# A change to a kernel

A Trainium2 kernel in raw Bass. Each change is traced through the code before it is run; then its result is given, and at the end why.

## The inputs

From the reference program:

~~~python
kernel_name = 'mk_macaron_d2_jaxref_r8_b60e42'
~~~

The reference program's inputs, by name, type and shape:

~~~text
L0_attn_x: float32 [16, 256, 128]
L0_attn_w_qkv: float32 [6, 128, 384]
L0_attn_w_out: float32 [6, 128, 128]
L0_attn_b_out: float32 [6, 128]
L0_attn_gamma: float32 [6, 128]
L0_attn_beta: float32 [6, 128]
L0_ffn_gate_w: float32 [8, 128]
L0_ffn_w_gate: float32 [8, 64, 128]
L0_ffn_w_up: float32 [8, 64, 128]
L0_ffn_w_down: float32 [8, 128, 64]
L1_attn_W_in: float32 [128, 512]
L1_attn_conv_k: float32 [4, 1, 256]
L1_attn_conv_b: float32 [256]
L1_attn_W_xproj: float32 [256, 48]
L1_attn_W_dt: float32 [16, 256]
L1_attn_b_dt: float32 [256]
L1_attn_A_log: float32 [256, 16]
L1_attn_D: float32 [256]
L1_attn_W_out: float32 [256, 128]
L1_ffn_wqkv: float32 [2, 128, 1536]
L1_ffn_q_scale: float32 [2, 64]
L1_ffn_k_scale: float32 [2, 64]
L1_ffn_wo: float32 [2, 512, 128]
L1_ffn_ln_g: float32 [2, 128]
L1_ffn_ln_b: float32 [2, 128]
L1_ffn_w1: float32 [2, 128, 682]
L1_ffn_b1: float32 [2, 682]
L1_ffn_w2: float32 [2, 341, 128]
L1_ffn_b2: float32 [2, 128]
~~~

## The kernel

This version passes the check below. Parts that the changes do not touch are left out, as marked.

~~~python
from contextlib import ExitStack
import numpy as np
import concourse.bass as bass
from concourse import mybir
FP32 = mybir.dt.float32
BF16 = mybir.dt.bfloat16
ALU = mybir.AluOpType
ACT = mybir.ActivationFunctionType
AX = mybir.AxisListType
P = 128
SEQS, SEQ_LEN, DIM = 16, 256, 128
TOKENS = SEQS * SEQ_LEN
TILES = TOKENS // P
# ... lines 14 to 21 left out
    def sem(self, name):
        if name not in self.sems:
            self.sems[name] = self.stack.enter_context(self.nc.semaphore(name))
        return self.sems[name]
# ... lines 26 to 32 left out
def load_stage(k):
    nc, dram = k.nc, k.dram
    k.psum = k.stack.enter_context(nc.psum_tensor("psum", [P, 8, 512], FP32))
    k.x = k.sbuf("x", [P, TILES, DIM])
    k.y = k.sbuf("y", [P, TILES, DIM])
    k.ident = k.sbuf("ident", [P, P])
# ... lines 39 to 48 left out
    with nc.Block() as block:
        @block.sync
        def _(sp):
# ... lines 52 to 54 left out
            sp.dma_start(k.ident[:], dram["ident"]).then_inc(k.loaded, 16)
# ... lines 56 to 64 left out
def settle(eng, sem, value):
    eng.wait_ge(sem, value)
    eng.nop(nofuse=True)
# ... lines 68 to 79 left out
def norm_statistics(k, dve, b, t, tile):
    nc = k.nc
    for j in range(b.tiles):
        last = nc.vector.bn_stats(b.stats[:, j, :], tile(j))
# ... lines 84 to 86 left out
        last = nc.vector.bn_aggr(b.mv[:, j, :], b.stats[:, j, :])
    last.then_inc(b.mean_done, 1)
    dve.wait_ge(b.mean_done, t + 1)
    nc.vector.tensor_scalar(b.var_eps[:], b.mv[:, :, 1], EPS, None, ALU.add).then_inc(b.var_ready, 1)
# ... lines 91 to 96 left out
        last = k.nc.vector.tensor_scalar(out(j), tile(j), b.mv[:, j, 0:1], b.rstd[:, j:j + 1],
                                         ALU.subtract, ALU.mult)
    last.then_inc(*done)
def moe_stage(k, name):
    nc, psum, x = k.nc, k.psum, k.x
    wg, wu, wd = k.const["moe_wg"], k.const["moe_wu"], k.const["moe_wd"]
    gate_w, sel, rank = k.const["moe_gate"], k.const["moe_sel"], k.const["moe_rank"]
    GT = 4
    GROUPS = TILES // GT
    W = GT * P
    C = MOE_CHUNKS
    with ExitStack() as mem:
        def sb(n, shape, dtype=FP32):
            return k.sbuf(f"{name}_{n}", shape, dtype, mem)
# ... lines 111 to 115 left out
        hT = sb("hT", [P, 2, W])
# ... lines 117 to 119 left out
        first = sb("first", [P, 2, GT])
# ... lines 121 to 133 left out
        hT_ready = k.sem(f"moe_hT_ready")
# ... lines 135 to 144 left out
        front = k.sem(f"moe_front_steps")
        FRONT = 6
        su_ready = k.sem(f"moe_su_ready")
        def bank(u):
# ... lines 149 to 154 left out
        def run(eng, work):
            work(eng, None, None, 0, 0)
            with eng.Fori(0, GROUPS // 2 - 1) as i:
                work(eng, 2 * i, 0, 2 * i + 1, 1)
                work(eng, 2 * i + 1, 1, 2 * i + 2, 0)
            work(eng, GROUPS - 2, 0, GROUPS - 1, 1)
            work(eng, GROUPS - 1, 1, None, None)
# ... lines 162 to 166 left out
        def gate(pe, t, u):
            pe.wait_ge(hT_ready, t + 1)
# ... lines 169 to 193 left out
        def pe_work(pe, t, u, n, un):
# ... lines 195 to 208 left out
        def row_statistics(dve, t, u):
            for j in range(GT):
                last = nc.vector.bn_stats(stats[:, u, j, :], x[:, bass.ts(GT * t + j, 1), :])
            last.then_inc(front, 1)
# ... lines 213 to 215 left out
            last.then_inc(front, 1)
            dve.wait_ge(front, FRONT * t + 2)
            nc.vector.tensor_scalar(var_eps[:, u, :], mv[:, u, :, 1], EPS, None, ALU.add).then_inc(var_ready, 1)
# ... lines 219 to 224 left out
        def choose(dve, t, u):
# ... lines 226 to 229 left out
            nc.vector.tensor_tensor(is_top[:, u], logits,
                                    top[:, u, :].unsqueeze(2).broadcast_to([P, GT, EXPERTS]),
                                    ALU.is_equal).then_inc(front, 1)
            dve.wait_ge(front, FRONT * t + 3)
            nc.vector.tensor_tensor(ranked[:, u], is_top[:, u], rank[:], ALU.mult).then_inc(front, 1)
            dve.wait_ge(front, FRONT * t + 4)
            nc.vector.tensor_reduce(first[:, u, :], ranked[:, u], AX.X, ALU.max).then_inc(front, 1)
            dve.wait_ge(front, FRONT * t + 5)
# ... lines 238 to 240 left out
            nc.vector.tensor_scalar(rw[:, u, :], tanh[:, u, :], 0.5, 0.5, ALU.mult, ALU.add).then_inc(front, 1)
            dve.wait_ge(front, FRONT * t + 6)
# ... lines 243 to 245 left out
        def hidden(dve, t, u, c):
            s = c % 2
            dve.wait_ge(silu_ready, C * t + c + 1)
            nc.vector.tensor_tensor(su[:, s, :], silu[:, s, :], slot(s, 1), ALU.mult).then_inc(su_ready, 1)
            dve.wait_ge(su_ready, C * t + c + 1)
            nc.vector.tensor_tensor(hid[:, s, :], su[:, s, :], slot(s, 2), ALU.mult).then_inc(hid_ready, 1)
        def dve_work(dve, t, u, n, un):
# ... lines 253 to 265 left out
        def act_work(act, t, u, n, un):
            for c in range(C):
# ... lines 268 to 270 left out
                if n is not None and c == 1:
                    act.wait_ge(hT_in_psum, n + 1)
                    nc.scalar.activation(hT[:, un, :], bank(un), ACT.Copy).then_inc(hT_ready, 1)
                if n is not None and c == 2:
                    act.wait_ge(top_ready, n + 1)
                    nc.scalar.activation(tanh[:, un, :], top[:, un, :], ACT.Tanh, scale=0.5).then_inc(tanh_ready, 1)
            if n is not None:
                act.wait_ge(hsT_in_psum, n + 1)
                nc.scalar.activation(hsT[:, un, :], bank(un), ACT.Copy)
                nc.scalar.activation(maskT[:, un, :], mask_bank[0:EXPERTS, :], ACT.Copy).then_inc(hsT_ready, 1)
        def pool_work(pool, t, u, n, un):
# ... lines 282 to 298 left out
def linear_attention_stage(k, name="lin"):
    nc, psum, x, y = k.nc, k.psum, k.x, k.y
    S = 4
    GROUPS = SEQS // S
    T = SEQ_LEN // P
    gamma, beta, bias = k.const["lin_gamma"], k.const["lin_beta"], k.const["lin_bias"]
    w_dram = k.dram["lin_w"]
    with ExitStack() as mem:
        def sb(n, shape):
            return k.sbuf(f"{name}_{n}", shape, FP32, mem)
        w = sb("w", [P, 2, 4 * P])
        h = sb("h", [P, S * T, P])
        hT = sb("hT", [P, S, SEQ_LEN])
# ... lines 312 to 327 left out
        hT_ready = k.sem(f"{name}_hT_ready")
# ... lines 329 to 340 left out
        out_in_psum = k.sem(f"{name}_out_in_psum")
# ... lines 342 to 353 left out
        def run(eng, work, front):
            def layer(l, p, last):
                with eng.Fori(0, GROUPS - 1) as g:
                    work(eng, l, p, g, (l, g + 1))
                work(eng, l, p, GROUPS - 1, None if last else (l + 1, 0))
            front(eng, 0, 0)
            with eng.Fori(0, LAYERS // 2 - 1) as i:
                layer(2 * i, 0, False)
                layer(2 * i + 1, 1, False)
            layer(LAYERS - 2, 0, False)
            layer(LAYERS - 1, 1, True)
        def unit(l, g, s):
            return SEQS * l + S * g + s
        def pe_front(pe, l, g):
            for s in range(S):
                if s == 0:
                    pe.wait_ge(h_ready, GROUPS * l + g + 1)
                for j in range(T):
                    last = nc.tensor.transpose(tr_ps(s)[:, j * P:(j + 1) * P], h[:, T * s + j, :], k.ident[:])
                last.then_inc(hT_in_psum, 1)
        def pe_work(pe, l, p, g, nxt):
            for s in range(S):
                if s == 0:
                    pe.wait_ge(w_loaded[p], 8 * (l - p) + 16)
                pe.wait_ge(hT_ready, unit(l, g, s) + 1)
# ... lines 379 to 402 left out
            for s in range(S):
# ... lines 404 to 407 left out
                last.then_inc(out_in_psum, 1)
# ... lines 409 to 412 left out
        def dve_front(dve, l, g):
# ... lines 414 to 416 left out
        def dve_work(dve, l, p, g, nxt):
# ... lines 418 to 425 left out
            for s in range(S):
# ... lines 427 to 429 left out
                for j in range(T):
                    last = nc.vector.tensor_scalar(expq[:, s, j, :], tr_ps(s)[:, j * P:(j + 1) * P],
                                                   inv[:, s, 1 + j:2 + j], None, ALU.mult)
                last.then_inc(expq_ready, 1)
            for s in range(S):
                dve.wait_ge(MT_in_psum, unit(l, g, s) + 1)
                nc.vector.tensor_scalar(MT[:, s, :], MT_ps(s), inv[:, s, 0:1], None, ALU.mult).then_inc(MT_ready, 1)
            if nxt is not None:
                dve_front(dve, *nxt)
            for s in range(S):
                dve.wait_ge(out_in_psum, unit(l, g, s) + 1)
                dve.wait_ge(bias_added, unit(l, g, s) + 1)
                rows = y[:, bass.ts(S * g + s, T), :]
                nc.vector.tensor_tensor(rows, out_ps(s).rearrange("p (j f) -> p j f", f=DIM), rows,
                                        ALU.add).then_inc(y_ready, 1)
        def act_front(act, l, g):
            for s in range(S):
                settle(act, hT_in_psum, unit(l, g, s) + 1)
                nc.scalar.activation(hT[:, s, :], tr_ps(s), ACT.Identity, bias=beta[:, bass.ts(l, 1)],
                                     scale=gamma[:, bass.ts(l, 1)]).then_inc(hT_ready, 1)
        def act_work(act, l, p, g, nxt):
            for s in range(S):
                act.wait_ge(max_ready, unit(l, g, s) + 1)
                nc.scalar.activation(expq_T[:, s, :], q_ps(s), ACT.Exp, bias=neg_max[:, s, 0:1],
                                     accum_out=sums[:, s, 0:1])
                for j in range(T):
                    last = nc.scalar.activation(expk[:, s, j, :], k_ps(s)[:, j * P:(j + 1) * P], ACT.Exp,
                                                bias=neg_max[:, s, 1 + j:2 + j], accum_out=sums[:, s, 1 + j:2 + j])
                last.then_inc(exp_ready, 1)
            for s in range(S):
                act.wait_ge(G_in_psum, unit(l, g, s) + 1)
                nc.scalar.activation(G[:, s, :], G_ps(s), ACT.Copy).then_inc(G_ready, 1)
            for s in range(S):
                act.wait_ge(F_in_psum, unit(l, g, s) + 1)
                nc.scalar.activation(F[:, s, :], F_ps(s), ACT.Copy).then_inc(F_ready, 1)
            if nxt is not None:
                act_front(act, *nxt)
        def pool_front(pool, l, g):
            norm_rstd(k, pool, inner, GROUPS * l + g)
            pool.wait_ge(h_ready, GROUPS * l + g + 1)
            for s in range(S):
                rows = y[:, bass.ts(S * g + s, T), :]
                nc.gpsimd.tensor_tensor(rows, rows, bias[:, bass.ts(l, 1), :].broadcast_to([P, T, DIM]),
                                        ALU.add).then_inc(bias_added, 1)
        def pool_work(pool, l, p, g, nxt):
            if nxt is not None:
                pool_front(pool, *nxt)
        with nc.Block() as block:
            @block.sync
            def _(sp):
                for p in range(2):
                    sp.dma_start(w[:, p, :], w_dram[p]).then_inc(w_loaded[p], 16)
                with sp.Fori(0, LAYERS // 2 - 1) as i:
                    for p in range(2):
                        sp.wait_ge(out_in_psum, SEQS * (2 * i + p + 1))
                        sp.dma_start(w[:, p, :], w_dram[bass.ts(2 * i + p + 2, 1)].rearrange("a p n -> p (a n)"))\
                          .then_inc(w_loaded[p], 16)
            @block.tensor
            def _(pe):
                run(pe, pe_work, pe_front)
            @block.vector
            def _(dve):
                with dve.Fori(0, GROUPS) as g:
                    norm_statistics(k, dve, outer, g, lambda j: x[:, bass.ts(S * T * g + j, 1), :])
                    norm_apply(k, dve, outer, g, lambda j: y_tile(g, j),
                               lambda j: x[:, bass.ts(S * T * g + j, 1), :], (y_ready, S))
                run(dve, dve_work, dve_front)
                dve.wait_ge(y_ready, SEQS * (LAYERS + 1))
                with dve.Fori(0, GROUPS) as g:
                    rows = bass.ts(g, S * T)
                    nc.vector.tensor_tensor(x[:, rows, :], x[:, rows, :], y[:, rows, :], ALU.add)
            @block.scalar
            def _(act):
                run(act, act_work, act_front)
            @block.gpsimd
            def _(pool):
                with pool.Fori(0, GROUPS) as g:
                    norm_rstd(k, pool, outer, g)
                run(pool, pool_work, pool_front)
SSM_INNER, SSM_STATE, SSM_RANK, SSM_TAPS = 256, 16, 16, 4
def state_space_stage(k, name="ssm"):
    nc, psum, x = k.nc, k.psum, k.x
    GT = 4
    GROUPS = TILES // GT
    W = GT * P
    GS = W // SEQ_LEN
# ... lines 516 to 521 stand in the diff
    with ExitStack() as mem:
        def sb(n, shape, dtype=FP32):
            return k.sbuf(f"{name}_{n}", shape, dtype, mem)
        A = sb("A", [P, C, N])
        h = sb("h", [P, GT, P])
        hT = sb("hT", [P, W])
        padded = sb("padded", [P, C, GS, PAD + SEQ_LEN])
        conv = sb("conv", [P, C, GS, SEQ_LEN])
        u_act = sb("u_act", [P, 2, C, W])
        z_act = sb("z_act", [P, 2, C, W])
        bc = sb("bc", [P, 2, W], BF16)
# ... lines 533 to 553 stand in the diff
        hT_ready = k.sem(f"{name}_hT_ready")
        xin_in_psum = k.sem(f"{name}_xin_in_psum")
        xin_ready = k.sem(f"{name}_xin_ready")
        z_in_psum = k.sem(f"{name}_z_in_psum")
        conv_steps = k.sem(f"{name}_conv_steps")
        u_ready = k.sem(f"{name}_u_ready")
        xdbl_in_psum = k.sem(f"{name}_xdbl_in_psum")
        split_steps = k.sem(f"{name}_split_steps")
        bc_ready = k.sem(f"{name}_bc_ready")
        dt_in_psum = k.sem(f"{name}_dt_in_psum")
        soft_steps = k.sem(f"{name}_soft_steps")
        soft_ready = k.sem(f"{name}_soft_ready")
        dt_ready = k.sem(f"{name}_dt_ready")
        dtu_ready = k.sem(f"{name}_dtu_ready")
        rows_in_psum = k.sem(f"{name}_rows_in_psum")
        decay_ready = k.sem(f"{name}_decay_ready")
        c_ready = k.sem(f"{name}_c_ready")
# ... lines 571 to 577 stand in the diff
        x_done = k.sem(f"{name}_x_done")
        def b_bank(n): return psum[:, n % 2, :]
# ... lines 580 to 588 stand in the diff
                work(eng, 2 * i, 0, 2 * i + 1, 2 * i - 1)
# ... lines 590 to 605 stand in the diff
            if n == 5:
                pe.wait_ge(xin_ready, t + 1)
                for c, bank in enumerate((FA, FB)):
                    last = nc.tensor.matmul(bank, w_in[:, (C + c) * P:(C + c + 1) * P], hT[:], start=True, stop=True)
                last.then_inc(z_in_psum, 1)
            if n == 9:
                pe.wait_ge(u_ready, t + 1)
                for c in range(C):
                    last = nc.tensor.matmul(FA, w_x[:, c, :], u_act[:, u, c, :], start=(c == 0), stop=(c == C - 1))
                last.then_inc(xdbl_in_psum, 1)
            if n == 11:
                pe.wait_ge(bc_ready, t + 1)
                for c, bank in enumerate((FA, FB)):
                    last = nc.tensor.matmul(bank, w_dt[:, c * P:(c + 1) * P], dt_low[:], start=True, stop=True)
                last.then_inc(dt_in_psum, 1)
# ... lines 621 to 653 stand in the diff
                norm_statistics(k, dve, norm, t, tile)
            if n == 3:
                norm_apply(k, dve, norm, t, lambda j: h[:, j:j + 1, :], tile, (h_ready, 1))
            if 5 <= n < 5 + SSM_TAPS:
                tap = n - 5
                if tap == 0:
                    dve.wait_ge(xin_ready, t + 1)
                for c in range(C):
                    src = padded[:, c, :, tap:tap + SEQ_LEN]
                    if tap == 0:
                        nc.vector.tensor_scalar(conv[:, c], src, taps[:, c, 0:1], conv_b[:, c:c + 1],
                                                ALU.mult, ALU.add).then_inc(conv_steps, 1)
                    else:
                        dve.wait_ge(conv_steps, C * SSM_TAPS * t + C * (tap - 1) + c + 1)
                        nc.vector.scalar_tensor_tensor(conv[:, c], src, taps[:, c, tap:tap + 1], conv[:, c],
                                                       ALU.mult, ALU.add).then_inc(conv_steps, 1)
            if n == 10:
                dve.wait_ge(xdbl_in_psum, t + 1)
                nc.vector.tensor_copy(high[64:P, :], FA[64:P, :]).then_inc(split_steps, 1)
                nc.vector.tensor_copy(dt_low[:], FA[0:SSM_RANK, :])
                nc.vector.tensor_copy(bc[0:64, u, :], FA[0:64, :])
                dve.wait_ge(split_steps, 3 * t + 1)
                nc.vector.tensor_tensor(rest[64:P, :], FA[64:P, :], high[64:P, :], ALU.subtract).then_inc(split_steps, 1)
                dve.wait_ge(split_steps, 3 * t + 2)
                nc.vector.tensor_copy(high[96:P, :], rest[96:P, :]).then_inc(split_steps, 1)
                nc.vector.tensor_copy(bc[64:96, u, :], rest[64:96, :])
                dve.wait_ge(split_steps, 3 * t + 3)
# ... lines 681 to 726 stand in the diff
                    last = nc.scalar.activation(padded[:, c, :, PAD:PAD + SEQ_LEN],
                                                bank.rearrange("p (q l) -> p q l", l=SEQ_LEN), ACT.Copy)
                last.then_inc(xin_ready, 1)
            if n == 8:
                act.wait_ge(z_in_psum, t + 1)
                for c, bank in enumerate((FA, FB)):
                    nc.scalar.activation(z_act[:, u, c, :], bank, ACT.Silu)
                act.wait_ge(conv_steps, C * SSM_TAPS * (t + 1))
                nc.scalar.activation(u_act[:, u], conv[:].rearrange("p c q l -> p c (q l)"), ACT.Silu).then_inc(u_ready, 1)
            if n == 11:
# ... lines 737 to 758 stand in the diff
            if n == 2:
# ... lines 760 to 793 stand in the diff
MASKED = -1e30
def local_attention_stage(k, name):
    nc, psum, x, y = k.nc, k.psum, k.x, k.y
    T = SEQ_LEN // P
    LAYERS = k.dram["loc_wa"].shape[0]
    HP = HEADS // 2
    HALF = HP // 2
    STEPS = 4
    QK = 2 * INNER
    GT = 4
    FGROUPS = TILES // GT
    GS = GT // T
    cos, sin, scale, scale_swapped = (k.const[f"loc_{n}"] for n in ("cos", "sin", "scale", "scale_swapped"))
    mask, ident_bf = k.const["loc_mask"], k.const["loc_ident"]
    ln_g, ln_b, b1, b2 = (k.const[f"loc_{n}"] for n in ("lng", "lnb", "b1", "b2"))
    with ExitStack() as mem:
        def sb(n, shape, dtype=FP32):
            return k.sbuf(f"{name}_{n}", shape, dtype, mem)
        rows_a = sb("rows_a", [P, 2, T, DIM])
        rows_f = sb("rows_f", [P, 2, GT, DIM])
        wa = sb("wa", [P, 3 * INNER + HP * DIM])
        w_qkv, w_o = wa[:, 0:3 * INNER], wa[:, 3 * INNER:].rearrange("p (c n) -> p c n", n=DIM)
        wf = sb("wf", [P, 2 * HID_CHUNKS * P + HID_CHUNKS * DIM])
        w_1 = wf[:, 0:2 * HID_CHUNKS * P].rearrange("p (c n) -> p c n", n=P)
        w_2 = wf[:, 2 * HID_CHUNKS * P:].rearrange("p (c n) -> p c n", n=DIM)
        rot_cos = sb("rot_cos", [P, LAYERS * T, 2, HEAD_DIM])
        rot_sin = sb("rot_sin", [P, LAYERS * T, 2, HEAD_DIM])
        hT = sb("hT", [P, SEQ_LEN])
        raw = sb("raw", [P, T, QK])
        square = sb("square", [P, T, QK])
        ss = sb("ss", [P, T, 2 * HEADS])
        ss_guard = sb("ss_guard", [P, T, 2 * HEADS])
        inv_norm = sb("inv_norm", [P, T, 2 * HEADS])
        by_sin = sb("by_sin", [P, T, QK])
        qk = sb("qk", [P, T, QK])
        qT = sb("qT", [P, 2, HP, SEQ_LEN])
        kT = sb("kT", [P, 2, HP, SEQ_LEN])
# ... lines 831 to 837 left out
        oT = sb("oT", [P, HP, SEQ_LEN])
# ... lines 839 to 844 left out
        def sem(n):
            return k.sem(f"loc_{n}")
# ... lines 847 to 850 left out
        hT_in_psum, hT_ready = sem("hT_in_psum"), sem("hT_ready")
# ... lines 852 to 863 left out
        QK_BANKS = psum[:, 0:2, :]
        V_BANK = psum[:, 2, :]
        HT = psum[:, 3, 0:SEQ_LEN]
        ATTN = psum[:, 3, SEQ_LEN:2 * SEQ_LEN]
        PT_BANK = psum[:, 6, :]
        OT_BANK = psum[:, 7, :]
        def score_bank(e):
            return psum[:, 4 + e, :]
        def run_attention(eng, l, work, first):
            first(eng, l)
            with eng.Fori(0, SEQS // 2 - 1) as i:
                work(eng, l, 2 * i, 0, 2 * i + 1, 2 * i + 2, i + 1)
                work(eng, l, 2 * i + 1, 1, 2 * i + 2, 2 * i + 3, i + 1)
            work(eng, l, SEQS - 2, 0, SEQS - 1, None, None)
            work(eng, l, SEQS - 1, 1, None, None, None)
        def seq(l, t):
# ... lines 880 to 882 left out
        def transpose_rows(pe, l, t, u, pair):
            pe.wait_ge(sh_for_attn[u], 48 * (SEQS // 2 * l + pair + 1))
            for j in range(T):
                last = nc.tensor.transpose(HT[:, j * P:(j + 1) * P], rows_a[:, u, j, :], k.ident[:])
            last.then_inc(hT_in_psum, 1)
        def project_qk(pe, l, t, j):
            i = T * seq(l, t) + j
            if j == 0:
                pe.wait_ge(hT_ready, seq(l, t) + 1)
# ... lines 892 to 898 left out
        def project_v(pe, l, t, j):
            pe.wait_ge(v_ready, START + T * seq(l, t) + j)
# ... lines 901 to 914 left out
        def scores(pe, l, t, u, half):
            if half == 0:
                pe.wait_ge(qkT_ready, START + 2 * T * (seq(l, t) + 1))
            else:
                pe.wait_ge(shifted_ready, STEPS * seq(l, t) + 2)
# ... lines 920 to 922 left out
            for c in range(HALF):
                for w in range(SEQ_LEN // WINDOW):
                    rows = slice(WINDOW * (w % 2), WINDOW * (w % 2) + WINDOW)
# ... lines 926 to 938 left out
        def transpose_prob(pe, l, t, a):
            pe.wait_ge(prob_ready, STEPS * seq(l, t) + a + 1)
# ... lines 941 to 943 left out
        def weighted(pe, l, t, u, a):
            half, e = a // 2, a % 2
            if a == 0:
                pe.wait_ge(v_ready, START + T * (seq(l, t) + 1))
            if e == 0:
                pe.wait_ge(oT_ready, START + 2 * seq(l, t) + half)
            pe.wait_ge(prob_T_ready, STEPS * seq(l, t) + a + 1)
# ... lines 951 to 960 left out
        def attention_out(pe, l, t, after):
            pe.wait_ge(oT_ready, START + 2 * seq(l, t) + 2)
            if after is not None:
                pe.wait_ge(hT_ready, seq(l, after) + 1)
# ... lines 965 to 969 left out
        def pe_first(pe, l):
            transpose_rows(pe, l, 0, 0, 0)
            for j in range(T):
                project_qk(pe, l, 0, j)
                project_v(pe, l, 0, j)
            transpose_rows(pe, l, 1, 1, 0)
            for j in range(T):
                for b in range(2):
                    transpose_qk(pe, l, 0, j, b)
        def pe_attention(pe, l, t, u, nxt, after, pair):
# ... lines 980 to 990 left out
            if after is not None:
                pe.wait_ge(y_for_ffn, START + seq(l, t))
# ... lines 993 to 1013 left out
        def head_squares(dve, l, t, j):
            i = T * seq(l, t) + j
            dve.wait_ge(square_ready, i + 1)
            nc.vector.tensor_reduce(ss[:, j], by_head(square[:, j]), AX.X, ALU.add).then_inc(ss_ready, 1)
            dve.wait_ge(ss_ready, i + 1)
            nc.vector.tensor_scalar(ss_guard[:, j], ss[:, j], 1e-24, None, ALU.max).then_inc(guard_ready, 1)
        def times_cos(dve, l, t, j):
            dve.wait_ge(raw_ready, START + T * seq(l, t) + j + 1)
            nc.vector.tensor_tensor(heads(qk[:, j]), heads(raw[:, j]), table(rot_cos, l, j), ALU.mult)\
              .then_inc(by_cos_ready, 1)
        def rotated(dve, l, t, j):
# ... lines 1025 to 1027 left out
            nc.vector.tensor_tensor(qk[:, j], qk[:, j], by_sin[:, j], ALU.add).then_inc(sum_ready, 1)
        def unit_norm(dve, l, t, j):
# ... lines 1030 to 1032 left out
            nc.vector.tensor_tensor(by_head(qk[:, j]), by_head(qk[:, j]),
                                    inv_norm[:, j].unsqueeze(2).broadcast_to([P, 2 * HEADS, HEAD_DIM]),
                                    ALU.mult).then_inc(rot_ready, 1)
        def by_row(ap):
            return ap.rearrange("p (g c) -> p g c", c=P)
        def minus_top(dve, l, t, a):
            bank = by_row(score_bank(a % 2))
            dve.wait_ge(scores_in_psum, 2 * seq(l, t) + a // 2 + 1)
            nc.vector.tensor_reduce(top[:, a, :], bank, AX.X, ALU.max).then_inc(top_ready, 1)
            dve.wait_ge(top_ready, STEPS * seq(l, t) + a + 1)
            nc.vector.tensor_tensor(by_row(prob[:, a]), bank, top[:, a, :].unsqueeze(2).broadcast_to([P, STEPS, P]),
                                    ALU.subtract).then_inc(shifted_ready, 1)
        def row_totals(dve, l, t, a):
            idx = STEPS * seq(l, t) + a
            dve.wait_ge(exp_ready, idx + 1)
            nc.vector.tensor_reduce(total[:, a, :], by_row(prob[:, a]), AX.X, ALU.add).then_inc(total_ready, 1)
            dve.wait_ge(total_ready, idx + 1)
            nc.vector.reciprocal(inv_total[:, a, :], total[:, a, :]).then_inc(inv_total_ready, 1)
        def dve_first(dve, l):
            for j in range(T):
                times_cos(dve, l, 0, j)
                head_squares(dve, l, 0, j)
            for j in range(T):
                rotated(dve, l, 0, j)
                unit_norm(dve, l, 0, j)
        def dve_attention(dve, l, t, u, nxt, after, pair):
# ... lines 1059 to 1074 left out
            dve.wait_ge(attn_in_psum, START + seq(l, t) + 1)
            rows = y[:, bass.ts(t, T), :]
            nc.vector.tensor_tensor(rows, ATTN.rearrange("p (j f) -> p j f", f=DIM), rows,
                                    ALU.add).then_inc(y_for_ffn, 1)
        def copy_hT(act, l, t):
            act.wait_ge(hT_in_psum, seq(l, t) + 1 + FREE)
            nc.scalar.activation(hT[:], HT, ACT.Copy).then_inc(hT_ready, 1)
        def copy_qk(act, l, t, j):
            i = T * seq(l, t) + j
            act.wait_ge(qk_in_psum, i + 1)
            nc.scalar.activation(raw[:, j], QK_BANKS.rearrange("p b n -> p (b n)"), ACT.Copy).then_inc(raw_ready, 1)
        def square_qk(act, l, t, j):
            act.wait_ge(raw_ready, START + T * seq(l, t) + j + 1)
            nc.scalar.activation(square[:, j], raw[:, j], ACT.Square).then_inc(square_ready, 1)
        def copy_v(act, l, t, u, j):
            act.wait_ge(v_in_psum, T * seq(l, t) + j + 1)
            half = slice(64, P) if j == 0 else slice(0, 64)
            nc.scalar.activation(v_mid[half, u, :], V_BANK[half, :], ACT.Copy)
            nc.scalar.activation(v[:, u, j, :], V_BANK, ACT.Copy).then_inc(v_ready, 1)
        def copy_qkT(act, l, t, u, j, b):
            act.wait_ge(qkT_in_psum, 2 * (T * seq(l, t) + j) + b + 1)
            dst = (qT, kT)[b]
            nc.scalar.activation(dst[:, u, :, j * P:(j + 1) * P],
                                 QK_BANKS[:, b, :].rearrange("p (c n) -> p c n", n=P), ACT.Copy).then_inc(qkT_ready, 1)
        def exponential(act, l, t, a):
            act.wait_ge(shifted_ready, STEPS * seq(l, t) + a + 1)
            nc.scalar.activation(prob[:, a], prob[:, a], ACT.Exp).then_inc(exp_ready, 1)
        def copy_prob_T(act, l, t, a):
            act.wait_ge(prob_T_in_psum, STEPS * seq(l, t) + a + 1)
            nc.scalar.activation(prob_T[:, a % 2, :], PT_BANK, ACT.Copy).then_inc(prob_T_ready, 1)
        def copy_oT(act, l, t, half):
            act.wait_ge(oT_in_psum, STEPS * seq(l, t) + 2 * half + 2)
            nc.scalar.activation(oT[:, HALF * half:HALF * (half + 1), :],
                                 OT_BANK.rearrange("p (c n) -> p c n", n=SEQ_LEN), ACT.Copy).then_inc(oT_ready, 1)
        def act_first(act, l):
            copy_hT(act, l, 0)
            for j in range(T):
                copy_qk(act, l, 0, j)
                square_qk(act, l, 0, j)
                copy_v(act, l, 0, 0, j)
            copy_hT(act, l, 1)
            for j in range(T):
                for b in range(2):
                    copy_qkT(act, l, 0, 0, j, b)
# ... lines 1119 to 1151 left out
        def times_sin(pool, l, t, j):
# ... lines 1153 to 1157 left out
            nc.gpsimd.tensor_tensor(heads(by_sin[:, j])[:, :, :, hi], heads(raw[:, j])[:, :, :, lo],
                                    table(rot_sin, l, j, hi), ALU.mult).then_inc(by_sin_ready, 1)
        def divide(pool, l, t, a):
            pool.wait_ge(inv_total_ready, STEPS * seq(l, t) + a + 1)
            nc.gpsimd.tensor_tensor(by_row(prob[:, a]), by_row(prob[:, a]),
                                    inv_total[:, a, :].unsqueeze(2).broadcast_to([P, STEPS, P]),
                                    ALU.mult).then_inc(prob_ready, 1)
# ... lines 1165 to 1182 left out
        C = HID_CHUNKS
        def group(l, g):
# ... lines 1185 to 1192 left out
        def pe_ffn(pe, l, g, u, n, un, pair):
# ... lines 1194 to 1196 left out
            def down(c):
                pe.wait_ge(hid_ready, C * group(l, g) + c + 1)
                if c == 0:
                    pe.wait_ge(y_for_attn, SEQS + GS * group(l, g))
# ... lines 1201 to 1205 left out
            if g is not None:
                pe.wait_ge(fhT_ready, group(l, g) + 1)
# ... lines 1208 to 1212 left out
            if n is not None:
                pe.wait_ge(fh_ready, group(l, n) + 1 + FREE)
# ... lines 1215 to 1219 left out
        def dve_ffn(dve, l, g, u, n, un, pair):
            def hidden(c):
                idx = C * group(l, g) + c
                dve.wait_ge(gelu_ready, idx + 1)
                nc.vector.scalar_tensor_tensor(hid[:, c, :], a_bank(c), b1[:, bass.ts(2 * C * l + c, 1)],
                                               gelu[:, c, :], ALU.add, ALU.mult).then_inc(hid_ready, 1)
# ... lines 1226 to 1233 left out
            if g is not None:
                hidden(1)
                hidden(2)
                dve.wait_ge(ffn_in_psum, START + group(l, g) + 1)
                dve.wait_ge(bias_added, group(l, g) + 1)
                rows = y[:, bass.ts(g, GT), :]
                nc.vector.tensor_tensor(rows, F_OUT.rearrange("p (j f) -> p j f", f=DIM), rows,
                                        ALU.add).then_inc(y_for_attn, GS)
        def act_ffn(act, l, g, u, n, un, pair):
            def gate(c):
                settle(act, up_done, C * group(l, g) + c + 1)
                nc.scalar.activation(gelu[:, c, :], g_bank(c), ACT.Gelu,
                                     bias=b1[:, bass.ts(2 * C * l + C + c, 1)]).then_inc(gelu_ready, 1)
# ... lines 1247 to 1249 left out
            if n is not None:
                settle(act, fhT_in_psum, group(l, n) + 1)
                nc.scalar.activation(fhT[:, un, :], F_HT, ACT.Identity, bias=ln_b[:, bass.ts(l, 1)],
                                     scale=ln_g[:, bass.ts(l, 1)]).then_inc(fhT_ready, 1)
            if g is not None:
                gate(2)
        def pool_ffn(pool, l, g, u, n, un, pair):
            if n is not None:
                norm_rstd(k, pool, inner, group(l, n))
                settle(pool, sh_for_ffn[un], 48 * (FGROUPS // 2 * l + pair + 1))
                rows = y[:, bass.ts(n, GT), :]
                nc.gpsimd.tensor_tensor(rows, rows, b2[:, bass.ts(l, 1), :].broadcast_to([P, GT, DIM]),
                                        ALU.add).then_inc(bias_added, 1)
        def shift_rows(sp, dst, tile, n, done):
# ... lines 1264 to 1266 left out
            sp.dma_start(dst[1:P, :, H:DIM], src[0:P - 1, :, H:DIM]).then_inc(done, 16)
            sp.dma_start(dst[0:1, 1::2, H:DIM], src[P - 1:P, 0::2, H:DIM]).then_inc(done, 16)
        with nc.Block() as block:
            @block.sync
            def _(sp):
                sp.wait_ge(edge_zero, 2)
                with sp.Fori(0, LAYERS) as l:
# ... lines 1274 to 1279 left out
                    with sp.Fori(0, SEQS // 2) as i:
                        for u in range(2):
                            t = 2 * i + u
                            sp.wait_ge(hT_in_psum, seq(l, t) + 1)
                            sp.wait_ge(y_for_attn, seq(l, t) + 1)
                            shift_rows(sp, rows_a[:, u], t, T, sh_for_attn[u])
                    with sp.Fori(0, FGROUPS // 2) as i:
                        for u in range(2):
                            g = 2 * i + u
                            sp.wait_ge(fh_ready, group(l, g) + 1)
                            sp.wait_ge(y_for_ffn, START + SEQS * l + GS * (g + 1))
                            shift_rows(sp, rows_f[:, u], g, GT, sh_for_ffn[u])
            @block.tensor
            def _(pe):
                pe.sem_inc(hT_in_psum, FREE)
# ... lines 1295 to 1304 left out
            def _(dve):
# ... lines 1306 to 1323 left out
                with dve.Fori(0, TILES // (2 * GT)) as g:
                    rows = bass.ts(g, 2 * GT)
# ... lines 1326 to 1370 left out
def shape_constants():
# ... lines 1372 to 1393 left out
    own, before, never = j <= i, j >= i, np.zeros((WINDOW, WINDOW), bool)
    rows = [np.concatenate([own, never], 1), np.concatenate([before, own], 1),
# ... lines 1396 to 1400 left out
def layouts(i):
# ... lines 1402 to 1418 left out
    low, rows = wx[:, :SSM_RANK], wx[:, SSM_RANK:]
# ... lines 1420 to 1443 left out
    scale = np.stack([i["L1_ffn_q_scale"], i["L1_ffn_k_scale"]], axis=1)
# ... lines 1445 to 1463 left out
~~~

## The check

Each version is built for the chip and then run in the instruction-level simulator with its race detector on. The run must end, and the outputs must be finite and agree with the reference within bounds. A version can fail by a data race, a semaphore race, a deadlock, NaN or inf, wrong values, a read of memory that it has not written, or a refusal by the build. The simulator fills memory that was never written with NaN and refuses most reads of bytes that still belong to an earlier tile.

## Change 1, to the kernel above

~~~diff
--- before.py
+++ after.py
@@ -516,6 +516,8 @@
     C = SSM_INNER // P
     N = SSM_STATE
     PAD = SSM_TAPS - 1
+    DEPTH = 4
+    LAG = 2
     w_in, w_x, w_dt, w_out = k.const["ssm_win"], k.const["ssm_wx"], k.const["ssm_wdt"], k.const["ssm_wout"]
     taps, conv_b, b_dt, skip = k.const["ssm_taps"], k.const["ssm_convb"], k.const["ssm_bdt"], k.const["ssm_d"]
     a_log, pick = k.const["ssm_alog"], k.const["ssm_pick"]
@@ -533,21 +535,20 @@
         high = sb("high", [P, W], BF16)
         rest = sb("rest", [P, W])
         dt_low = sb("dt_low", [SSM_RANK, W])
-        soft_abs = sb("soft_abs", [P, C, W])
-        soft_exp = sb("soft_exp", [P, C, W])
-        soft_ln = sb("soft_ln", [P, C, W])
+        soft = sb("soft", [P, C, W])
         soft_pos = sb("soft_pos", [P, C, W])
         dt = sb("dt", [P, 2, C, W])
         dtu = sb("dtu", [P, 2, C, W])
-        decay = sb("decay", [P, 2, C, W])
-        drive = sb("drive", [P, 2, C, W])
-        state = sb("state", [P, 2, C, W])
-        c_row = sb("c_row", [P, 2, W])
-        read = sb("read", [P, 2, C, W])
+        decay = sb("decay", [P, DEPTH, C * GS, SEQ_LEN])
+        drive = sb("drive", [P, DEPTH, C, W])
+        state = sb("state", [P, DEPTH, C, W])
+        c_row = sb("c_row", [P, DEPTH, W])
+        read = sb("read", [P, DEPTH, C, W])
         gated = sb("gated", [P, C, W])
         norm = add_norm_buffers(k, f"{name}_norm", f"{name}_norm", GT, mem)
         A_exp_ready = k.sem(f"{name}_A_exp_ready")
         A_ready = k.sem(f"{name}_A_ready")
+        starts_zero = k.sem(f"{name}_starts_zero")
         padding_zero = k.sem(f"{name}_padding_zero")
         h_ready = k.sem(f"{name}_h_ready")
         hT_in_psum = k.sem(f"{name}_hT_in_psum")
@@ -571,7 +572,7 @@
         drive_ready = k.sem(f"{name}_drive_ready")
         state_ready = k.sem(f"{name}_state_ready")
         read_ready = k.sem(f"{name}_read_ready")
-        y_in_psum = k.sem(f"{name}_y_in_psum")
+        y_added = k.sem(f"{name}_y_added")
         y_left = k.sem(f"{name}_y_left")
         gated_ready = k.sem(f"{name}_gated_ready")
         out_in_psum = k.sem(f"{name}_out_in_psum")
@@ -580,9 +581,10 @@
         def c_bank(n): return psum[:, 2 + n % 2, :]
         def y_bank(c): return psum[:, 4 + c, :]
         FA, FB = psum[:, 6, :], psum[:, 7, :]
-        def run(eng, work, front, finish):
+        def run(eng, work, first, front, last):
             for n in range(N):
                 front(eng, n, 0, 0)
+            first(eng)
             work(eng, 0, 0, 1, None)
             work(eng, 1, 1, 2, 0)
             with eng.Fori(1, GROUPS // 2 - 1) as i:
@@ -590,16 +592,19 @@
                 work(eng, 2 * i + 1, 1, 2 * i + 2, 2 * i)
             work(eng, GROUPS - 2, 0, GROUPS - 1, GROUPS - 3)
             work(eng, GROUPS - 1, 1, None, GROUPS - 2)
-            for n in range(2):
-                finish(eng, n, GROUPS - 1, 1)
-        def pe_front(pe, n, t, u):
+            last(eng)
+        def ahead(t, u, nxt, m):
+            return (t, u, m) if m < N else (nxt, 1 - u, m - N)
+        def pe_front(pe, n, t, u, prev=None):
             if n == 3:
                 pe.wait_ge(h_ready, t + 1)
                 for j in range(GT):
-                    last = nc.tensor.transpose(FA[:, j * P:(j + 1) * P], h[:, j, :], k.ident[:])
+                    last = nc.tensor.transpose(FB[:, j * P:(j + 1) * P], h[:, j, :], k.ident[:])
                 last.then_inc(hT_in_psum, 1)
             if n == 4:
                 pe.wait_ge(hT_ready, t + 1)
+                if prev is not None:
+                    pe.wait_ge(x_done, prev + 1)
                 for c, bank in enumerate((FA, FB)):
                     last = nc.tensor.matmul(bank, w_in[:, c * P:(c + 1) * P], hT[:], start=True, stop=True)
                 last.then_inc(xin_in_psum, 1)
@@ -621,33 +626,48 @@
         def rows(t, u, n):
             nc.tensor.matmul(b_bank(n), pick[:, n, :], bc[:, u, :], start=True, stop=True)
             nc.tensor.matmul(c_bank(n), pick[:, N + n, :], bc[:, u, :], start=True, stop=True).then_inc(rows_in_psum, 1)
-        def pe_finish(pe, n, t, u):
-            if n == 1:
-                pe.wait_ge(gated_ready, t + 1)
-                for j in range(GT):
-                    for c in range(C):
-                        last = nc.tensor.matmul(FA[:, j * P:(j + 1) * P], gated[:, c, j * P:(j + 1) * P],
-                                                w_out[:, c, :], start=(c == 0), stop=(c == C - 1))
-                last.then_inc(out_in_psum, 1)
+        def pe_rows_ahead(pe, t, u, nxt, n):
+            g, v, m = ahead(t, u, nxt, n + 2)
+            if g is not None:
+                pe.wait_ge(drive_ready, N * t + n + 1)
+                pe.wait_ge(c_ready, N * t + n + 1)
+                if m == 0:
+                    pe.wait_ge(bc_ready, g + 1)
+                rows(g, v, m)
+        def accumulate(pe, t, n, before):
+            pe.wait_ge(read_ready, DEPTH + N * t + n + 1)
+            if n == 0 and before is not None:
+                pe.wait_ge(y_left, before + 1)
+            for c in range(C):
+                last = nc.tensor.matmul(y_bank(c), k.ident[:], read[:, n % DEPTH, c, :],
+                                        start=(n == 0), stop=(n == N - 1))
+            last.then_inc(y_added, 1)
+        def pe_out(pe, t):
+            pe.wait_ge(gated_ready, t + 1)
+            for j in range(GT):
+                for c in range(C):
+                    last = nc.tensor.matmul(FA[:, j * P:(j + 1) * P], gated[:, c, j * P:(j + 1) * P],
+                                            w_out[:, c, :], start=(c == 0), stop=(c == C - 1))
+            last.then_inc(out_in_psum, 1)
+        def pe_first(pe):
+            pe.wait_ge(bc_ready, 1)
+            rows(0, 0, 0)
+            rows(0, 0, 1)
         def pe_work(pe, t, u, nxt, prev):
-            pe.wait_ge(bc_ready, t + 1)
-            rows(t, u, 0)
-            rows(t, u, 1)
             for n in range(N):
-                pe.wait_ge(read_ready, N * t + n + 1)
-                if n == 0 and prev is not None:
-                    pe.wait_ge(y_left, prev + 1)
-                for c in range(C):
-                    last = nc.tensor.matmul(y_bank(c), k.ident[:], read[:, n % 2, c, :],
-                                            start=(n == 0), stop=(n == N - 1))
-                if n == N - 1:
-                    last.then_inc(y_in_psum, 1)
-                if n + 2 < N:
-                    rows(t, u, n + 2)
-                if prev is not None:
-                    pe_finish(pe, n, prev, 1 - u)
+                pe_rows_ahead(pe, t, u, nxt, n)
+                if n >= LAG:
+                    accumulate(pe, t, n - LAG, prev)
+                elif prev is not None:
+                    accumulate(pe, prev, N + n - LAG, None)
+                if n == 4 and prev is not None:
+                    pe_out(pe, prev)
                 if nxt is not None:
-                    pe_front(pe, n, nxt, 1 - u)
+                    pe_front(pe, n, nxt, 1 - u, prev)
+        def pe_last(pe):
+            for n in range(N - LAG, N):
+                accumulate(pe, GROUPS - 1, n, None)
+            pe_out(pe, GROUPS - 1)
         def dve_front(dve, n, t, u):
             def tile(j): return x[:, bass.ts(GT * t + j, 1), :]
             if n == 2:
@@ -681,46 +701,59 @@
                 nc.vector.tensor_tensor(bc[96:P, u, :], rest[96:P, :], high[96:P, :], ALU.subtract).then_inc(bc_ready, 1)
             if n == 13:
                 dve.wait_ge(soft_ready, t + 1)
-                nc.vector.tensor_tensor(dt[:, u], soft_ln[:], soft_pos[:], ALU.add).then_inc(dt_ready, 1)
+                nc.vector.tensor_tensor(dt[:, u], soft[:], soft_pos[:], ALU.add).then_inc(dt_ready, 1)
                 dve.wait_ge(dt_ready, t + 1)
                 nc.vector.tensor_tensor(dtu[:, u], dt[:, u], u_act[:, u], ALU.mult).then_inc(dtu_ready, 1)
-        def dve_finish(dve, n, t, u):
+        def dve_gate(dve, t, u):
+            dve.wait_ge(y_added, DEPTH + N * (t + 1))
+            for c in range(C):
+                last = nc.vector.scalar_tensor_tensor(gated[:, c, :], u_act[:, u, c, :], skip[:, c:c + 1],
+                                                      y_bank(c), ALU.mult, ALU.add)
+            last.then_inc(y_left, 1)
+            dve.wait_ge(y_left, t + 1)
+            nc.vector.tensor_tensor(gated[:], gated[:], z_act[:, u], ALU.mult).then_inc(gated_ready, 1)
+        def dve_out(dve, t):
+            dve.wait_ge(out_in_psum, t + 1)
+            group = x[:, bass.ts(t, GT), :]
+            nc.vector.tensor_tensor(group, FA.rearrange("p (j f) -> p j f", f=DIM), group, ALU.add).then_inc(x_done, 1)
+        def dve_drive(dve, t, u, n):
             if n == 0:
-                dve.wait_ge(y_in_psum, t + 1)
-                for c in range(C):
-                    last = nc.vector.scalar_tensor_tensor(gated[:, c, :], u_act[:, u, c, :], skip[:, c:c + 1],
-                                                          y_bank(c), ALU.mult, ALU.add)
-                last.then_inc(y_left, 1)
-                dve.wait_ge(y_left, t + 1)
-                nc.vector.tensor_tensor(gated[:], gated[:], z_act[:, u], ALU.mult).then_inc(gated_ready, 1)
-            if n == 1:
-                dve.wait_ge(out_in_psum, t + 1)
-                group = x[:, bass.ts(t, GT), :]
-                nc.vector.tensor_tensor(group, FA.rearrange("p (j f) -> p j f", f=DIM), group, ALU.add).then_inc(x_done, 1)
+                dve.wait_ge(dtu_ready, t + 1)
+            dve.wait_ge(rows_in_psum, N * t + n + 1)
+            dve.wait_ge(state_ready, N * t + n + 1)
+            nc.vector.tensor_tensor(drive[:, n % DEPTH], dtu[:, u],
+                                    psum[:, n % 2:n % 2 + 1, :].broadcast_to([P, C, W]), ALU.mult).then_inc(drive_ready, 1)
+        def dve_scan(dve, t, n):
+            idx = N * t + n
+            dve.wait_ge(drive_ready, idx + 1)
+            dve.wait_ge(decay_ready, idx + 1)
+            dve.wait_ge(read_ready, idx + 1)
+            nc.vector.tensor_tensor_scan(state[:, n % DEPTH].rearrange("p c w -> p (c w)"),
+                                         decay[:, n % DEPTH].rearrange("p s l -> p (s l)"),
+                                         drive[:, n % DEPTH].rearrange("p c w -> p (c w)"), 0.0, ALU.mult, ALU.add)\
+              .then_inc(state_ready, 1)
+        def dve_first(dve):
+            dve_drive(dve, 0, 0, 0)
         def dve_work(dve, t, u, nxt, prev):
-            dve.wait_ge(dtu_ready, t + 1)
             for n in range(N):
-                s = n % 2
-                dve.wait_ge(rows_in_psum, N * t + n + 1)
-                for c in range(C):
-                    last = nc.vector.tensor_tensor(drive[:, s, c, :], dtu[:, u, c, :], b_bank(n), ALU.mult)
-                last.then_inc(drive_ready, 1)
-                dve.wait_ge(drive_ready, N * t + n + 1)
-                dve.wait_ge(decay_ready, N * t + n + 1)
-                for c in range(C):
-                    for q in range(GS):
-                        seq = slice(q * SEQ_LEN, (q + 1) * SEQ_LEN)
-                        last = nc.vector.tensor_tensor_scan(state[:, s, c, seq], decay[:, s, c, seq],
-                                                            drive[:, s, c, seq], 0.0, ALU.mult, ALU.add)
-                last.then_inc(state_ready, 1)
+                g, v, m = ahead(t, u, nxt, n + 1)
+                if g is not None:
+                    dve_drive(dve, g, v, m)
+                dve_scan(dve, t, n)
                 if prev is not None:
-                    dve_finish(dve, n, prev, 1 - u)
+                    if n == 2:
+                        dve_gate(dve, prev, 1 - u)
+                    if n == 4:
+                        dve_out(dve, prev)
                 if nxt is not None:
                     dve_front(dve, n, nxt, 1 - u)
+        def dve_last(dve):
+            dve_gate(dve, GROUPS - 1, 1)
+            dve_out(dve, GROUPS - 1)
         def act_front(act, n, t, u):
             if n == 3:
                 act.wait_ge(hT_in_psum, t + 1)
-                nc.scalar.activation(hT[:], FA, ACT.Copy).then_inc(hT_ready, 1)
+                nc.scalar.activation(hT[:], FB, ACT.Copy).then_inc(hT_ready, 1)
             if n == 4:
                 act.wait_ge(xin_in_psum, t + 1)
                 for c, bank in enumerate((FA, FB)):
@@ -737,22 +770,33 @@
                 act.wait_ge(dt_in_psum, t + 1)
                 for c, bank in enumerate((FA, FB)):
                     nc.scalar.activation(soft_pos[:, c, :], bank, ACT.Relu, bias=b_dt[:, c:c + 1])
-                    last = nc.scalar.activation(soft_abs[:, c, :], bank, ACT.Abs, bias=b_dt[:, c:c + 1])
+                    last = nc.scalar.activation(soft[:, c, :], bank, ACT.Abs, bias=b_dt[:, c:c + 1])
                 last.then_inc(soft_steps, 1)
             if n == 12:
                 act.wait_ge(soft_steps, 2 * t + 1)
-                nc.scalar.activation(soft_exp[:], soft_abs[:], ACT.Exp, scale=-1.0).then_inc(soft_steps, 1)
+                nc.scalar.activation(soft[:], soft[:], ACT.Exp, scale=-1.0).then_inc(soft_steps, 1)
                 act.wait_ge(soft_steps, 2 * t + 2)
-                nc.scalar.activation(soft_ln[:], soft_exp[:], ACT.Ln, bias=1.0).then_inc(soft_ready, 1)
+                nc.scalar.activation(soft[:], soft[:], ACT.Ln, bias=1.0).then_inc(soft_ready, 1)
+        def act_decay(act, t, u, n):
+            if n == 0:
+                act.wait_ge(dt_ready, t + 1)
+            act.wait_ge(state_ready, N * t + n + 1)
+            for c in range(C):
+                last = nc.scalar.activation(decay[:, n % DEPTH, GS * c:GS * (c + 1), 1:SEQ_LEN],
+                                            dt[:, u, c, :].rearrange("p (q l) -> p q l", l=SEQ_LEN)[:, :, 1:SEQ_LEN],
+                                            ACT.Exp, scale=A[:, c, n:n + 1])
+            last.then_inc(decay_ready, 1)
+        def act_first(act):
+            act.wait_ge(starts_zero, 1)
+            act_decay(act, 0, 0, 0)
         def act_work(act, t, u, nxt, prev):
-            act.wait_ge(dt_ready, t + 1)
             for n in range(N):
-                s = n % 2
                 act.wait_ge(rows_in_psum, N * t + n + 1)
-                for c in range(C):
-                    last = nc.scalar.activation(decay[:, s, c, :], dt[:, u, c, :], ACT.Exp, scale=A[:, c, n:n + 1])
-                last.then_inc(decay_ready, 1)
-                nc.scalar.activation(c_row[:, s, :], c_bank(n), ACT.Copy).then_inc(c_ready, 1)
+                act.wait_ge(read_ready, N * t + n + 1)
+                nc.scalar.activation(c_row[:, n % DEPTH, :], c_bank(n), ACT.Copy).then_inc(c_ready, 1)
+                g, v, m = ahead(t, u, nxt, n + 1)
+                if g is not None:
+                    act_decay(act, g, v, m)
                 if nxt is not None:
                     act_front(act, n, nxt, 1 - u)
         def pool_front(pool, n, t, u):
@@ -760,34 +804,39 @@
                 norm_rstd(k, pool, norm, t)
         def pool_work(pool, t, u, nxt, prev):
             for n in range(N):
-                s = n % 2
-                pool.wait_ge(state_ready, N * t + n + 1)
+                s = n % DEPTH
+                pool.wait_ge(state_ready, DEPTH + N * t + n + 1)
                 pool.wait_ge(c_ready, N * t + n + 1)
+                settle(pool, y_added, N * t + n + 1)
                 nc.gpsimd.tensor_tensor(read[:, s], state[:, s],
                                         c_row[:, s:s + 1, :].broadcast_to([P, C, W]), ALU.mult).then_inc(read_ready, 1)
                 if nxt is not None:
                     pool_front(pool, n, nxt, 1 - u)
-        def nothing(eng, n, t, u):
+        def nothing(eng, *step):
             pass
         with nc.Block() as block:
             @block.tensor
             def _(pe):
-                run(pe, pe_work, pe_front, pe_finish)
+                pe.sem_inc(y_added, DEPTH)
+                run(pe, pe_work, pe_first, pe_front, pe_last)
             @block.vector
             def _(dve):
+                dve.sem_inc(state_ready, DEPTH)
                 nc.vector.memset(padded[:], 0.0).then_inc(padding_zero, 1)
+                nc.vector.memset(decay[:, :, :, 0:1], 0.0).then_inc(starts_zero, 1)
                 dve.wait_ge(A_exp_ready, 1)
                 nc.vector.tensor_scalar(A[:], A[:], -1.0, None, ALU.mult).then_inc(A_ready, 1)
-                run(dve, dve_work, dve_front, dve_finish)
+                run(dve, dve_work, dve_first, dve_front, dve_last)
             @block.scalar
             def _(act):
                 nc.scalar.activation(A[:], a_log[:], ACT.Exp).then_inc(A_exp_ready, 1)
                 act.wait_ge(A_ready, 1)
                 act.wait_ge(padding_zero, 1)
-                run(act, act_work, act_front, nothing)
+                run(act, act_work, act_first, act_front, nothing)
             @block.gpsimd
             def _(pool):
-                run(pool, pool_work, pool_front, nothing)
+                pool.sem_inc(read_ready, DEPTH)
+                run(pool, pool_work, nothing, pool_front, nothing)
 HEADS, HEAD_DIM, WINDOW = 8, 64, 64
 INNER = HEADS * HEAD_DIM
 HID_CHUNKS = 3
~~~

### Trace

1. Hunks in order.
- `DEPTH = 4`, `LAG = 2` are added.
- `soft_abs/soft_exp/soft_ln` merge into one `soft`. `decay`, `drive`, `state`, `c_row` and `read` go from 2 to 4 slots, and `decay` becomes `[P, DEPTH, C * GS, SEQ_LEN]`. `starts_zero` is added.
- `y_in_psum` becomes `y_added`.
- `run` takes `first` and `last`, and `ahead` maps step m to this group or the next.
- `pe_front`: transposes go to FB (bank 7), and n == 4 waits for `x_done`.
- PE: `pe_rows_ahead`, lagged `accumulate`, `pe_out`, `pe_first`, `pe_last`.
- DVE: `dve_gate`, `dve_out`, `dve_drive` one step ahead, one scan of 1024 columns.
- ACT: hT copied from FB, softplus in place, `act_decay` one step ahead.
- Pool: slot n % 4, plus a `y_added` wait. Three `sem_inc(..., DEPTH)` and a memset of the decay start columns.

2. Ring slots. With C = 2, W = 512, N = 16, let idx = 16t + n. Since 16 is divisible by 4, n % 4 equals idx % 4 across groups.
- `state_ready` starts at 4. `dve_drive` and `act_decay` wait for idx + 1: idx 0..3 pass at once, and idx 4 needs 5, so scan 0 is done and slot 0 of drive and decay is free. idx 127 needs 128, which is scan 123.
- `read_ready` starts at 4. The scan and the `c_row` copy wait idx + 1, so read idx-4 is finished. `accumulate` waits `DEPTH + N * t + n + 1`, so read idx itself is finished.
- `y_added` starts at 4. Pool waits idx + 1, so accumulation idx-4 has released `read[:, s]`. Pool also waits `DEPTH + N * t + n + 1` on `state_ready`.
Every ring closes on a completion count. Each seeded semaphore is raised only by one engine, with its seed issued first in that engine's body, so no foreign increment can meet a wait.

3. Does the lookahead scan take the right drive? DVE issues drive idx+1 and then scan idx. The scan waits `drive_ready` idx + 1, which drive idx supplies. Drive idx+1 writes another slot. RAW on the same engine is covered by that wait, which matters because the Trainium skill says DRAIN alone does not make a same-engine read-after-write safe.

4. The merged scan runs over 1024 columns: C * GS = 4 segments of 256. Column 0 of each must carry decay 0. `memset(decay[:, :, :, 0:1], 0.0)` covers 4 slots × 4 segments. `act_decay` writes `1:SEQ_LEN` of segments 2c and 2c+1 from dt columns 1..255, so the zeros survive. At l = 0 the result is 0 · previous + drive, which equals the old start from 0.0 for finite values. ACT waits `starts_zero` before its first decay, and the scan waits `decay_ready`, so the memset is ordered before the scan reads it. All 1024 decay columns have a writer.

5. Rows banks. `pe_rows_ahead(n)` writes rows n+2 into banks n%2 and 2+n%2 after `drive_ready` and `c_ready` reach idx + 1, the two readers of row n. `pe_first` writes rows 0 and 1. At n = 14, m = 0 for nxt waits `bc_ready` g + 1, supplied at DVE n == 10; n = 15 gives m = 1. In the last group `nxt` is None, so nothing is issued at n = 14, 15. Rows issued before any drive: two, in separate banks.

6. The new drive operand `psum[:, n % 2:n % 2 + 1, :].broadcast_to([P, C, W])` is the only PSUM tensor input beside SBUF `dtu`, so the one-PSUM-input rule holds. GpSimd touches only SBUF, `read`, `state` and `c_row` among it.

7. y banks 4 and 5. In work t, n = 0 and 1 accumulate steps 14 and 15 of prev, with stop at 15. n = 2 accumulates step 0 with start after `y_left` prev + 1. `dve_gate` at DVE n == 2 waits `DEPTH + N * (t + 1)`, so all 16 of prev are in. Work 0 skips its first two. `pe_last` adds 14 and 15 of group 7 and `dve_last` gates with u = 1. Each y bank holds one open group, so no start clears another's bits.

8. FA and FB. At n == 3 PE writes FB for nxt. FB's last reader was ACT n == 11; `h_ready` comes from DVE after its `soft_ready` wait of that front, so the read is over. `pe_out` at n == 4 writes FA after `gated_ready`, also behind that same DVE wait. Then xin writes FA and FB: FB after `hT_ready`, FA after `x_done` prev + 1, raised by `dve_out`. Closed on both banks; while DVE reads FA, PE is held.

9. Deadlock, middle trip, n = 2..4.
- PE n = 2: rows 4 need drive 2 (DVE n = 1) and c 2 (ACT n = 2), then `y_left`. DVE n = 2: drive 3 needs rows 3 (PE n = 1), scan 2 needs decay 2 (ACT n = 1), the gate needs PE n = 1. No cycle.
- PE n = 3: c 3 comes at the head of ACT n = 3, before ACT waits `hT_in_psum`. `h_ready` needs DVE n = 3, whose drive 4 uses rows issued at PE n = 2.
- PE n = 4: c 4 follows ACT n = 3, released by PE n = 3. `x_done` needs DVE n = 4: rows 5 from PE n = 3, decay 5 not needed, decay 4 from ACT n = 3, read 0 from Pool. It completes.
- Pool step n needs accumulation n-4, done at PE n-2, which itself needs read n-4.
- n = 15: drive of nxt needs `dtu_ready` from DVE n = 13, and decay of nxt needs `dt_ready` from there too. At the end `pe_last` needs only reads 126 and 127.

10. Overwritten doubles.
- `z_act[:, 1-u]` is written at ACT n == 8 after `z_in_psum`; PE issued that after `pe_out`'s `gated_ready` wait, so the gate's read of prev is over.
- `u_act` waits on `conv_steps` from DVE n = 8, past the gate.
- `dt` for nxt is written at DVE n == 13 to the half prev's decays used; scans of this group already waited `decay_ready` beyond those.
- `bc` likewise lies behind `rows_in_psum`.
- `gated` is rewritten after `dve_out` waited for `out_in_psum`.

11. In-place `soft`: Abs, Exp, Ln are separated by `soft_steps` 2t+1 and 2t+2. The next Abs waits `dt_in_psum`, behind `bc_ready` from a DVE that had already waited `dt_ready`, so the add has read `soft`. Same addresses elementwise; closed.

12. Space. Growth is 4 × 8192 + 4096 − 8192 = 28672 bytes per partition. Printed buffers of the stage come to about 135 KiB, with x, y and ident about 168 KiB. About 208 KiB is usable, leaving about 40 KiB for constants whose sizes are mostly left out, so the total cannot be formed. `pick` in bf16 at 8 KiB and the other SSM weights near 5 KiB fit; the rest stays an open risk.

13. Names and signatures: `run(eng, work, first, front, last)` matches all four calls, `nothing(eng, *step)` accepts both shapes, and no printed use of `y_in_psum` or `soft_ln` remains.

14. Weighing: no ordering, bank or value fault was found. The riskiest new access is PE's xin write to FA right after `pe_out`, closed by `pe.wait_ge(x_done, prev + 1)`. The remaining doubt is SBUF space with unseen constants. The forecast is that the version should pass.

Verdict before the run: it passes the check (chance of passing: 83 in 100).

### Result

The version passed the check.

## Why change 1 passed

A near version failed with a data race:

~~~text
RaceCondition: Single-core race (core 0)
WRITE(ssm_drive_sb) without proper synchronization with prior op READ(ssm_drive_sb) which is DVE instruction #3175, but this WRITE is only synchronized with DVE instructions through #3173.
[cut]
~~~

From that version to this one:

~~~diff
--- before.py
+++ after.py
@@ -541,5 +541,5 @@
         dtu = sb("dtu", [P, 2, C, W])
         decay = sb("decay", [P, DEPTH, C * GS, SEQ_LEN])
-        drive = sb("drive", [P, 2, C, W])
+        drive = sb("drive", [P, DEPTH, C, W])
         state = sb("state", [P, DEPTH, C, W])
         c_row = sb("c_row", [P, DEPTH, W])
@@ -596,5 +596,5 @@
         def ahead(t, u, nxt, m):
             return (t, u, m) if m < N else (nxt, 1 - u, m - N)
-        def pe_front(pe, n, t, u, first=True):
+        def pe_front(pe, n, t, u, prev=None):
             if n == 3:
                 pe.wait_ge(h_ready, t + 1)
@@ -604,6 +604,6 @@
             if n == 4:
                 pe.wait_ge(hT_ready, t + 1)
-                if not first:
-                    pe.wait_ge(x_done, t)
+                if prev is not None:
+                    pe.wait_ge(x_done, prev + 1)
                 for c, bank in enumerate((FA, FB)):
                     last = nc.tensor.matmul(bank, w_in[:, c * P:(c + 1) * P], hT[:], start=True, stop=True)
@@ -664,5 +664,5 @@
                     pe_out(pe, prev)
                 if nxt is not None:
-                    pe_front(pe, n, nxt, 1 - u, first=False)
+                    pe_front(pe, n, nxt, 1 - u, prev)
         def pe_last(pe):
             for n in range(N - LAG, N):
@@ -721,6 +721,7 @@
                 dve.wait_ge(dtu_ready, t + 1)
             dve.wait_ge(rows_in_psum, N * t + n + 1)
-            nc.vector.tensor_tensor(drive[:, n % 2], dtu[:, u],
-                                    b_bank(n).unsqueeze(1).broadcast_to([P, C, W]), ALU.mult).then_inc(drive_ready, 1)
+            dve.wait_ge(state_ready, N * t + n + 1)
+            nc.vector.tensor_tensor(drive[:, n % DEPTH], dtu[:, u],
+                                    psum[:, n % 2:n % 2 + 1, :].broadcast_to([P, C, W]), ALU.mult).then_inc(drive_ready, 1)
         def dve_scan(dve, t, n):
             idx = N * t + n
@@ -730,5 +731,5 @@
             nc.vector.tensor_tensor_scan(state[:, n % DEPTH].rearrange("p c w -> p (c w)"),
                                          decay[:, n % DEPTH].rearrange("p s l -> p (s l)"),
-                                         drive[:, n % 2].rearrange("p c w -> p (c w)"), 0.0, ALU.mult, ALU.add)\
+                                         drive[:, n % DEPTH].rearrange("p c w -> p (c w)"), 0.0, ALU.mult, ALU.add)\
               .then_inc(state_ready, 1)
         def dve_first(dve):
~~~

The easiest place to break is the drive ring, because `dve_drive` for step idx+1 is now issued before `dve_scan` for step idx. The passing lines are `dve.wait_ge(state_ready, N * t + n + 1)` with four slots `drive[:, n % DEPTH]`. `state_ready` is seeded with `DEPTH`, so drive idx proceeds only after scan idx-4, the last reader of its slot. Drive 4 needs 5, which is four plus scan 0.

In the near version `drive` had two slots and `dve_drive` waited only for `rows_in_psum` and, at n == 0, for `dtu_ready`. Drive idx+1 then rewrites the slot that scan idx-1, the last drive or scan instruction issued before it on DVE, reads. The message fits: the WRITE to `ssm_drive_sb` follows a READ by DVE instruction #3175, but is synchronized only through #3173. The message does not name the writer's id, but in the printed code only `dve_drive` writes `drive` and only `dve_scan` reads it. Queue order alone did not satisfy the checker.

The deciding rule fits the message: a DVE rewrite needs a wait or an explicit drain covering the earlier DVE read. The Trainium skill page on VectorE measures only the read-after-write case on a chip and does not say what happens for a write after a read, so harm on a chip is not shown.

The other rings follow the same seeded count: step 2's waits on `state_ready`, `read_ready` and `y_added`.

The trace in hindsight. The forecast was right. Step 2 decided it: it matched the four slots of `drive` to the `state_ready` wait, the very wait and slot count that the near version lacks.

Step 9 has one false phrase: "`pe_last` needs only reads 126 and 127". It also calls `pe_out(pe, GROUPS - 1)`, which waits for `gated_ready` at 8, raised by `dve_last`; that gate needs `y_added` at 132, which accumulations 126 and 127 complete, so there is still no cycle.

Step 12 left the space total open, and `pick` at 8 KiB in bf16 rested on left-out constant shapes; the pass settles that the kernel fits.

To carry over. When a producer is moved one step ahead of its consumer on the same DVE queue, count which earlier reader last used the slot it rewrites, and find the semaphore wait that covers that reader's completion.
